# A change to a kernel

A Trainium2 kernel in Tile for eight cores. Each change is traced through the code before it is run; then its result is given, and at the end why.

## The inputs

From the reference program:

~~~python
kernel_name = 'mk_flamingo_gated_d1_seqx_r8_ebb956'
~~~

The reference program's inputs, by name, type and shape, before any split over the cores:

~~~text
x: bfloat16 [32, 100, 128]
ctx_1024: bfloat16 [32, 1444, 128]
g_xattn: bfloat16 [1]
g_ffn: bfloat16 [1]
L0_xattn_Wq: bfloat16 [128, 128]
L0_xattn_Wk: bfloat16 [128, 128]
L0_xattn_Wv: bfloat16 [128, 128]
L0_xattn_Wo: bfloat16 [128, 128]
L0_xattn_bo: bfloat16 [128]
L0_ffn_router_w: bfloat16 [8, 128]
L0_ffn_w1: bfloat16 [8, 128, 256]
L0_ffn_w2: bfloat16 [8, 256, 128]
~~~

## The kernel

This version passes the check below.

~~~python
import numpy as np
from concourse import bass, mybir
F32 = mybir.dt.float32
BF = mybir.dt.bfloat16
ALU = mybir.AluOpType
ACT = mybir.ActivationFunctionType
ENG = mybir.EngineType
CORES = ("core_a", "core_b", "hbm")
NB, T, D, E = 4, 100, 128, 8
NK = 448
def input_shard_spec():
    return {"x": (CORES, None, None), "ctx_1024": (CORES, None, None)}
def kernel(tc, ins, outs):
    nc = tc.nc
    x, ctx, out = ins["x"], ins["ctx_1024"], outs[0]
    SCALE = float(1.0 / np.sqrt(np.float32(8)))
    uid = [0]
    with (
        tc.sbuf_pool(name="sb", bufs=1) as sb,
        tc.psum_pool(name="ps", bufs=1) as ps,
        tc.manual_schedule(engines={ENG.PE, ENG.Activation, ENG.DVE, ENG.Pool, ENG.SP}),
    ):
        def bank(k, shape, dt=F32, nb=1):
            uid[0] += 1
            n = int(np.prod(shape[1:]))
            t = ps.tile(
                [128, nb * (512 if dt == F32 else 1024)], dt, offset=2048 * k, name=f"b{k}_{uid[0]}"
            )
            v = t[0 : shape[0], 0:n]
            if len(shape) == 3:
                v = v.rearrange("p (a b) -> p a b", a=shape[1])
            elif len(shape) == 4:
                v = v.rearrange("p (a b c) -> p a b c", a=shape[1], b=shape[2])
            return v
        def S(shape, dt, nm):
            return sb.tile(shape, dt, name=nm)
        xt = S([T, 2, 2, D], BF, "xt")
        nc.sync.dma_start(
            out=xt[:].rearrange("p h j d -> p h (j d)"),
            in_=x.rearrange("b t d -> (b t d)").rearrange("(h p f) -> p h f", h=2, p=T),
        )
        ct = S([T, 4, D], BF, "ct")
        nc.scalar.dma_start(
            out=ct[:].rearrange("q r d -> q (r d)"),
            in_=ctx[:, 0:T, :].rearrange("b (p r) d -> b p (r d)", r=4),
        )
        wa = {n: S([D, D], BF, "wa" + n) for n in ["Wk", "Wq", "Wv", "Wo"]}
        nc.sync.dma_start(out=wa["Wk"][:], in_=ins["L0_xattn_Wk"][:, :])
        nc.sync.dma_start(out=wa["Wq"][:], in_=ins["L0_xattn_Wq"][:, :])
        nc.scalar.dma_start(out=wa["Wv"][:], in_=ins["L0_xattn_Wv"][:, :])
        gs = S([T, 2], BF, "gs")
        nc.sync.dma_start(out=gs[:, 0:1], in_=ins["g_xattn"][:].partition_broadcast(T))
        nc.sync.dma_start(out=gs[:, 1:2], in_=ins["g_ffn"][:].partition_broadcast(T))
        bo = S([T, D], BF, "bo")
        nc.sync.dma_start(out=bo[:], in_=ins["L0_xattn_bo"][:].partition_broadcast(T))
        rw = S([E, D], BF, "rw")
        nc.sync.dma_start(out=rw[:], in_=ins["L0_ffn_router_w"][:, :])
        nc.sync.dma_start(out=wa["Wo"][:], in_=ins["L0_xattn_Wo"][:, :])
        w1s = S([D, E, 256], BF, "w1s")
        nc.sync.dma_start(out=w1s[:], in_=ins["L0_ffn_w1"].rearrange("e d f -> d e f"))
        w2s = S([128, E, 2, D], BF, "w2s")
        nc.sync.dma_start(
            out=w2s[:].rearrange("p e c d -> p e (c d)"),
            in_=ins["L0_ffn_w2"].rearrange("e (p c) d -> p e (c d)", c=2),
        )
        warm_in = S([128, 512], BF, "warm_in")
        nc.vector.memset(warm_in[:], 0.0)
        def warm(n, k, cols=512):
            w = bank(k, [128, cols])
            for _ in range(n):
                nc.tensor.matmul(w, warm_in[:, 0:128], warm_in[:, 0:cols], start=True, stop=True)
        scr = S([1, 2], F32, "scr")
        nc.vector.memset(scr[:], 0.0)
        nc.scalar.activation(scr[:, 1:2], scr[:, 0:1], ACT.Exp)
        identb = S([128, 128], BF, "identb")
        nc.gpsimd.memset(identb[:], 1.0)
        nc.gpsimd.affine_select(
            identb[:], identb[:], pattern=[[-1, 128]], compare_op=ALU.is_equal, fill=0.0, base=0, channel_multiplier=1
        )
        tri = S([128, 64], BF, "tri")
        nc.vector.memset(tri[:], 1.0)
        for hh in range(2):
            tv = tri[64 * hh : 64 * hh + 64, :]
            nc.gpsimd.affine_select(
                tv, tv, pattern=[[1, 64]], compare_op=ALU.is_ge, fill=0.0, base=0, channel_multiplier=-1
            )
        ntri = S([128, 36], BF, "ntri")
        nc.vector.memset(ntri[:], 0.0)
        for hh in range(2):
            tv = ntri[64 * hh : 64 * hh + 64, :]
            nc.gpsimd.affine_select(
                tv, tv, pattern=[[1, 36]], compare_op=ALU.is_ge, fill=-1e30, base=0, channel_multiplier=-1
            )
        hm3 = S([128, 4, 4], F32, "hm3")
        nc.vector.memset(hm3[:], 1.0)
        nc.gpsimd.affine_select(
            hm3[:], hm3[:], pattern=[[-32, 4], [-8, 4]], compare_op=ALU.is_ge, fill=0.0, base=0, channel_multiplier=1
        )
        nc.gpsimd.affine_select(
            hm3[:], hm3[:], pattern=[[32, 4], [8, 4]], compare_op=ALU.is_ge, fill=0.0, base=7, channel_multiplier=-1
        )
        sts = S([T, 4, 2, 9], F32, "sts")
        nc.vector.memset(sts[:], 0.0)
        nc.vector.memset(sts[:, :, :, 8:9], 128.0 * 1e-5)
        mhalf = S([T, 1], F32, "mhalf")
        nc.vector.memset(mhalf[:], -0.5)
        identf = S([128, 128], F32, "identf")
        nc.vector.tensor_copy(identf[:], identb[:])
        hm = S([128, 4], F32, "hm")
        nc.vector.tensor_reduce(
            hm[:], hm3[:].rearrange("p g j -> p j g"), axis=mybir.AxisListType.X, op=ALU.max
        )
        ctT = S([D, NK], BF, "ctT")
        nc.vector.memset(ctT[:, 400:NK], 0.0)
        vx = S([128, 4, 16, 9], BF, "vx")
        nc.vector.memset(vx[:, :, :, 8:9], 1.0)
        pA = [[S([128, 828], BF, f"pA{h}{g}") for g in range(2)] for h in range(2)]
        pB = [[S([128, 288], BF, f"pB{h}{g}") for g in range(2)] for h in range(2)]
        for h in range(2):
            for g in range(2):
                nc.vector.memset(pA[h][g][:, 800:828], 0.0)
        hTs = [S([128, 2, 428], BF, f"hT{i}") for i in range(3)]
        for i in range(3):
            nc.vector.memset(hTs[i][:, :, 400:428], 0.0)
        def ln_apply(dst, src, mv, rs):
            for j in range(2):
                nc.vector.tensor_scalar(
                    dst[:, j, :], src[:, j, :], mv[:, j, 0:1], rs[:, j : j + 1], ALU.subtract, ALU.mult
                )
        def ln_bn(src, i):
            for j in range(2):
                nc.vector.bn_stats(sts[:, i, j, 0:6], src[:, j, :])
        def ln_agg(i):
            mv = S([T, 2, 2], F32, f"mv{i}")
            for j in range(2):
                nc.vector.bn_aggr(mv[:, j, :], sts[:, i, j, :])
            return mv
        def ln_pow(mv, i):
            rs = S([T, 2], F32, f"rs{i}")
            nc.gpsimd.tensor_tensor(rs[:], mv[:, :, 1], mhalf[:].to_broadcast([T, 2]), ALU.pow)
            return mv, rs
        xc = [S([T, 2, D], BF, f"xc{h}") for h in range(2)]
        def ln_center(h, src, mv):
            for j in range(2):
                nc.vector.tensor_scalar(xc[h][:, j, :], src[:, j, :], mv[:, j, 0:1], None, ALU.subtract)
        def ln_scale(h, dst, rs):
            for j in range(2):
                nc.vector.tensor_scalar(dst[:, j, :], xc[h][:, j, :], rs[:, j : j + 1], None, ALU.mult)
        def wtrans(n, k, eng):
            p = bank(k, [128, D], BF)
            nc.tensor.transpose(p, wa[n][:], identb[:])
            w = S([128, D], BF, n + "T")
            eng(w[:], p)
            return w[:]
        qx = [S([128, 2, 4, T], BF, f"qx{h}") for h in range(2)]
        xn = [S([T, 2, D], BF, f"xn{h}") for h in range(2)]
        def query_T(h, copy):
            px = bank(6, [128, 2, T], BF)
            for j in range(2):
                nc.tensor.transpose(px[:, j, :], xn[h][:, j, :], identb[0:T, 0:T])
            xnT = S([128, 2 * T], BF, f"xnT{h}")
            copy(xnT[:].rearrange("p (t j) -> p j t", j=2), px)
            return xnT
        def q_mm(xnT, k):
            psq = bank(k, [128, 2, T])
            nc.tensor.matmul(psq.rearrange("p b t -> p (b t)"), WqT, xnT[:], start=True, stop=True)
            return psq
        warm(6, 7)
        pst = bank(0, [128, 4, T], BF)
        for r in range(4):
            nc.tensor.transpose(pst[:, r, :], ct[:, r, :], identb[0:T, 0:T])
        nc.scalar.copy(
            ctT[:, 0:400].rearrange("p (b q r) -> p r b q", b=4, r=4), pst.rearrange("p r (b q) -> p r b q", b=4)
        )
        ln_bn(xt[:, 0, :, :], 0)
        ln10 = ln_pow(ln_agg(0), 0)
        ln_bn(xt[:, 1, :, :], 1)
        mv1 = ln_agg(1)
        WkT = wtrans("Wk", 1, nc.vector.tensor_copy)
        ln11 = ln_pow(mv1, 1)
        selg = S([E, 4, 128], BF, "selg")
        nc.gpsimd.memset(selg[:], 1.0)
        nc.gpsimd.affine_select(
            selg[:], selg[:], pattern=[[-1, 4], [0, 128]], compare_op=ALU.is_equal, fill=0.0, base=-4,
            channel_multiplier=1,
        )
        WqT = wtrans("Wq", 2, nc.scalar.copy)
        psk = bank(4, [128, NK])
        nc.tensor.matmul(psk, WkT, ctT[:], start=True, stop=True)
        kT = S([128, NK], BF, "kT")
        nc.scalar.copy(kT[:], psk)
        ln_apply(xn[0], xt[:, 0, :, :], *ln10)
        xnT0 = query_T(0, nc.vector.tensor_copy)
        WvT = wtrans("Wv", 3, nc.scalar.copy)
        ln_apply(xn[1], xt[:, 1, :, :], *ln11)
        rst = S([E, 6], F32, "rst")
        rmv = S([E, 2], F32, "rmv")
        rwc = S([E, D], F32, "rwc")
        rwT = S([D, E], F32, "rwT")
        phg = S([T, 1], F32, "phg")
        warm(1, 7)
        q0a = q_mm(xnT0, 7)
        q0b = q_mm(xnT0, 2)
        psv = bank(5, [128, 2, 2, D])
        for hf in range(2):
            for ab in range(2):
                for bi in range(2):
                    k0 = (2 * hf + bi) * T + 64 * ab
                    nc.tensor.matmul(
                        psv[64 * bi : 64 * bi + 64, hf, ab, :], ctT[:, k0 : k0 + 64], WvT, start=True, stop=True
                    )
        for i in range(2):
            nc.vector.tensor_scalar(qx[0][:, :, i, :], q0a, hm[:, i : i + 1], None, ALU.mult)
        for i in range(2, 4):
            nc.scalar.mul(qx[0][:, :, i, :], q0b, hm[:, i : i + 1])
        xnT1 = query_T(1, nc.vector.tensor_copy)
        nc.vector.bn_stats(rst[:], rw[:])
        tg = S([T, 2], F32, "tg")
        nc.scalar.activation(tg[:], gs[:], ACT.Tanh)
        nc.scalar.copy(vx[:, :, :, 0:8], psv.rearrange("p h a (n d) -> p (h a) n d", d=8))
        def stile(k):
            uid[0] += 1
            return ps.tile([128, 2, 512], F32, offset=2048 * k, name=f"s{uid[0]}")
        def scores(h, gp, which, k):
            s = stile(k)
            for gi in range(2):
                g = 2 * gp + gi
                r = slice(32 * g, 32 * g + 32)
                if which == 1:
                    nc.tensor.matmul(
                        s[:, gi, 0:144].rearrange("p (j t) -> p j t", j=4), identb[:],
                        ntri[:].unsqueeze(1).to_broadcast([128, 4, 36]), start=True, stop=False,
                    )
            for gi in range(2):
                g = 2 * gp + gi
                r = slice(32 * g, 32 * g + 32)
                for bi in range(2):
                    k0 = (2 * h + bi) * T
                    o = slice(64 * bi, 64 * bi + 64)
                    if which == 0:
                        nc.tensor.matmul(
                            s[o, gi, 0:400], kT[r, k0 : k0 + 64],
                            qx[h][r, bi, :, :].rearrange("p j t -> p (j t)"), start=True, stop=True,
                        )
                    else:
                        nc.tensor.matmul(
                            s[o, gi, 0:144], kT[r, k0 + 64 : k0 + 128], qx[h][r, bi, :, 64:T],
                            start=False, stop=True,
                        )
            return s
        def expo(h, gp, which, s):
            n = 400 if which == 0 else 144
            p = (pA if which == 0 else pB)[h][gp]
            nc.scalar.activation(
                p[:, 0 : 2 * n].rearrange("p (g f) -> p g f", g=2), s[:, :, 0:n], ACT.Exp, scale=SCALE
            )
        def mask(h, gp):
            v = pA[h][gp][:, 0:800].rearrange("p (g t) -> p g t", g=8)[:, :, 0:64]
            nc.vector.tensor_tensor(v, v, tri[:].unsqueeze(1).to_broadcast([128, 8, 64]), ALU.mult)
        def pv(h, gp, ab, y):
            for hh in range(8):
                hd = gp * 8 + hh
                for bi in range(2):
                    if ab == 0:
                        rr = slice(64 * bi, 64 * bi + 64)
                        nc.tensor.matmul(
                            y[:, bi, 9 * hd : 9 * hd + 9], pA[h][gp][rr, hh * T : hh * T + 128],
                            vx[rr, 2 * h, hd, :], start=(hd == 0), stop=False,
                        )
                    else:
                        rr = slice(64 * bi, 64 * bi + 36)
                        nc.tensor.matmul(
                            y[64:T, bi, 9 * hd : 9 * hd + 9], pB[h][gp][rr, hh * 36 : hh * 36 + 36],
                            vx[rr, 2 * h + 1, hd, :], start=False, stop=False,
                        )
        def pv_close(h, y):
            for bi in range(2):
                rr = slice(64 * bi, 64 * bi + 64)
                nc.tensor.matmul(
                    y[:, bi, 144:153], pA[h][0][rr, 0:128], vx[rr, 2 * h, 0, :], start=False, stop=True
                )
        rD = S([T, 2, 2, 16], F32, "rD")
        yn = [S([T, 2, D], BF, f"yn{h}") for h in range(2)]
        yT = [S([128, T, 2], BF, f"yT{h}") for h in range(2)]
        x1 = [S([T, 2, D], F32, f"x1{h}") for h in range(2)]
        x2 = [S([T, 2, D], BF, f"x2{h}") for h in range(2)]
        x2T = [S([128, 2, T], BF, f"x2T{h}") for h in range(2)]
        x1F = [S([128, 2, T], F32, f"x1F{h}") for h in range(2)]
        yv = lambda p: p[0:T, :, 0:144].rearrange("p b (h n) -> p b h n", n=9)
        def norm_a(h, pyf):
            nc.vector.reciprocal(rD[:, h, :, :], yv(pyf)[:, :, :, 8])
        def norm_b(h, pyf):
            nc.vector.tensor_tensor(
                yn[h][:].rearrange("p b (n d) -> p b n d", d=8), yv(pyf)[:, :, :, 0:8],
                rD[:, h, :, :].unsqueeze(3).to_broadcast([T, 2, 16, 8]), ALU.mult,
            )
        def y_T(h, k, copy):
            p = bank(k, [128, 2, T], BF)
            for bi in range(2):
                nc.tensor.transpose(p[:, bi, :], yn[h][:, bi, :], identb[0:T, 0:T])
            copy(yT[h][:].rearrange("p t j -> p (t j)"), p.rearrange("p b t -> p (b t)"))
        def wo(h, k):
            p = bank(k, [T, 2, D])
            for j in range(2):
                nc.tensor.matmul(p[:, j, :], yT[h][:, :, j], WoT, start=True, stop=True)
            return p
        def resid(h, p):
            nc.vector.scalar_tensor_tensor(x1[h][:], p, tg[:, 0:1], xb[:, h, :, :], ALU.mult, ALU.add)
        def x1_T(h, k, copy):
            p = bank(k, [128, 2, T])
            for j in range(2):
                nc.tensor.transpose(p[:, j, :], x1[h][:, j, :], identf[0:T, 0:T])
            copy(x1F[h][:], p)
        def x2_T(h, k, copy):
            p = bank(k, [128, 2, T], BF)
            for j in range(2):
                nc.tensor.transpose(p[:, j, :], x2[h][:, j, :], identb[0:T, 0:T])
            copy(x2T[h][:], p)
        rt = [dict(
            m8=S([T, 2, 8], F32, f"m8{h}"), dl=S([T, 2], F32, f"dl{h}"),
            th=S([T, 2], F32, f"th{h}"), s=S([T, 2, E], F32, f"s{h}"), q=S([T, 2, E], F32, f"q{h}"),
        ) for h in range(2)]
        bc = lambda ap: ap.to_broadcast([T, 2, E])
        def logits(h, k):
            lg = bank(k, [T, 2, E])
            for j in range(2):
                nc.tensor.matmul(lg[:, j, :], x1F[h][:, j, :], rwT[:], start=True, stop=True)
            return lg
        def router_a(h, lg, rs):
            r = rt[h]
            for j in range(2):
                nc.vector.max(r["m8"][:, j, :], lg[:, j, :])
            for j in range(2):
                nc.vector.tensor_scalar(
                    r["dl"][:, j : j + 1], r["m8"][:, j, 0:1], r["m8"][:, j, 1:2], rs[:, j : j + 1],
                    ALU.subtract, ALU.mult,
                )
        def router_q(h, lg):
            r = rt[h]
            nc.vector.tensor_tensor(r["s"][:], lg, bc(r["m8"][:, :, 1:2]), ALU.is_ge)
            nc.vector.tensor_tensor(r["q"][:], lg, bc(r["m8"][:, :, 0:1]), ALU.is_equal)
            nc.vector.scalar_tensor_tensor(r["q"][:], r["q"][:], 2.0, r["s"][:], ALU.mult, ALU.subtract)
        def router_pool(h, lg, rs):
            r = rt[h]
            tt = nc.gpsimd.tensor_tensor
            for j in range(2):
                nc.vector.max(r["m8"][:, j, :], lg[:, j, :])
            tt(r["dl"][:], r["m8"][:, :, 0], r["m8"][:, :, 1], ALU.subtract)
            tt(r["dl"][:], r["dl"][:], rs[:], ALU.mult)
            router_b(h)
            nc.vector.tensor_tensor(r["s"][:], lg, bc(r["m8"][:, :, 1:2]), ALU.is_ge)
            nc.vector.tensor_tensor(r["q"][:], lg, bc(r["m8"][:, :, 0:1]), ALU.is_equal)
            tt(r["q"][:], r["q"][:], r["q"][:], ALU.add)
            tt(r["q"][:], r["q"][:], r["s"][:], ALU.subtract)
            tt(r["q"][:], r["q"][:], bc(r["th"][:].unsqueeze(2)), ALU.mult)
            tt(wg[h][:], r["q"][:], r["s"][:], ALU.add)
        def router_b(h):
            r = rt[h]
            nc.scalar.activation(r["th"][:], r["dl"][:], ACT.Tanh, scale=0.5)
        wg = [S([T, 2, E], F32, f"wg{h}") for h in range(2)]
        def router_c(h):
            r = rt[h]
            for j in range(2):
                nc.vector.scalar_tensor_tensor(
                    wg[h][:, j, :], r["q"][:, j, :], r["th"][:, j : j + 1], r["s"][:, j, :], ALU.mult, ALU.add
                )
        wgT = S([E, 2 * T], BF, "wgT")
        gb = S([128, 4, 200], BF, "gb")
        def gate_T(k, copy):
            p = bank(k, [E, 2, T])
            for j in range(2):
                nc.tensor.transpose(p[:, j, :], wg[1][:, j, :], identf[0:T, 0:T])
            copy(wgT[:], p.rearrange("p j t -> p (j t)"))
        def gate_bc(i, k, copy):
            p = bank(k, [128, 2, 200])
            for e in range(2):
                nc.tensor.matmul(p[:, e, :], selg[:, 2 * i + e, :], wgT[:], start=True, stop=True)
            copy(gb[:, 2 * i : 2 * i + 2, :], p)
        def mm1(h, ep):
            p = stile(2 * (ep % 2))
            for ei in range(2):
                for c in range(2):
                    nc.tensor.matmul(
                        p[:, ei, c * 200 : c * 200 + 200],
                        w1s[:, 2 * ep + ei, :].rearrange("p (f c) -> p c f", c=2)[:, c, :],
                        x2T[h][:].rearrange("p j t -> p (j t)"),
                        start=True, stop=True,
                    )
            return p
        def gelu(u, p):
            nc.scalar.activation(hTs[u % 3][:, :, 0:400], p[:, :, 0:400], ACT.Gelu)
        def gate(u, i, n):
            v = hTs[u % 3][:, i % 2 : i % 2 + n, 0:400].rearrange("p e (c t) -> p e c t", c=2)
            g = gb[:, i : i + n, :].unsqueeze(2).to_broadcast([128, n, 2, 200])
            nc.vector.tensor_tensor(v, v, g, ALU.mult)
        def mm2g(u, pa, i):
            h, ep = units[u]
            for c in range(2):
                for j in range(2):
                    o = c * 200 + j * T
                    nc.tensor.matmul(
                        pa[:, j, :], hTs[u % 3][:, i, o : o + 128], w2s[:, 2 * ep + i, c, :],
                        start=False, stop=(u == 7 and i == 1 and c == 1 and j == 1),
                    )
        def mm2(u):
            h, ep = units[u]
            p = bank(4 + u % 2, [128, 2, 2, D])
            for ei in range(2):
                for j in range(2):
                    for c in range(2):
                        o = c * 200 + j * T
                        nc.tensor.matmul(
                            p[:, ei, j, :], hTs[u % 3][:, ei, o : o + 128], w2s[:, 2 * ep + ei, c, :],
                            start=(c == 0), stop=(c == 1),
                        )
            return p
        prod = [S([T, 2, 2, D], BF, f"prod{i}") for i in range(3)]
        ob = [S([T, 256], BF, f"ob{h}") for h in range(2)]
        def comb(u, p):
            h, ep = units[u]
            w = wg[h][:, :, 2 * ep : 2 * ep + 2].rearrange("p j e -> p e j").unsqueeze(3)
            nc.vector.tensor_tensor(prod[u % 3][:], p[0:T], w.to_broadcast([T, 2, 2, D]), ALU.mult)
        def acc(u, pa):
            for ei in range(2):
                nc.tensor.matmul(
                    pa.rearrange("p j d -> p (j d)"), identb[0:T, :],
                    prod[u % 3][:, ei, :, :].rearrange("p j d -> p (j d)"),
                    start=(u % 4 == 0 and ei == 0), stop=(u == 3 and ei == 1),
                )
        def final(h, pa):
            nc.vector.scalar_tensor_tensor(
                ob[h][:].rearrange("p (j d) -> p j d", j=2), pa[0:T], phg[:], x1[h][:], ALU.mult, ALU.add
            )
        every = S([T, 2, 8, 256], BF, "every")
        def send(h):
            ev = every[:, h, :, :]
            with tc.collective(replica_groups=[list(range(8))], shared_outs=[ev], sems=1) as cc:
                (recv,) = cc.sems
                inc = cc.remote_dma_broadcast_einops(ev, ob[h][:], remote_sem=recv, repeat="R p f -> S p R f")
                cc.wait_inc(recv, inc, acquire=[ev])
            dst = out.rearrange("b t d -> (b t d)").rearrange("(r h p f) -> h p r f", r=8, h=2, p=T)
            nc.sync.dma_start(out=dst[h], in_=ev)
        warm(2, 3)
        a00 = scores(0, 0, 0, 0)
        expo(0, 0, 0, a00)
        a01 = scores(0, 1, 0, 2)
        expo(0, 1, 0, a01)
        q1 = q_mm(xnT1, 7)
        qs1 = S([128, 2, T], BF, "qs1")
        nc.vector.tensor_copy(qs1[:], q1)
        b00 = scores(0, 0, 1, 4)
        expo(0, 0, 1, b00)
        for i in range(4):
            nc.vector.tensor_scalar(qx[1][:, :, i, :], qs1[:], hm[:, i : i + 1], None, ALU.mult)
        warm(2, 6)
        b01 = scores(0, 1, 1, 0)
        expo(0, 1, 1, b01)
        WoT = wtrans("Wo", 6, nc.vector.tensor_copy)
        mask(0, 0)
        mask(0, 1)
        bt = S([T, D], F32, "bt")
        xb = S([T, 2, 2, D], F32, "xb")
        nc.gpsimd.tensor_scalar(bt[:], bo[:], tg[:, 0:1], None, ALU.mult)
        nc.gpsimd.tensor_tensor(
            xb[:].rearrange("p h j d -> p (h j) d"), bt[:].unsqueeze(1).to_broadcast([T, 4, D]),
            xt[:].rearrange("p h j d -> p (h j) d"), ALU.add,
        )
        a10 = scores(1, 0, 0, 2)
        expo(1, 0, 0, a10)
        a11 = scores(1, 1, 0, 4)
        expo(1, 1, 0, a11)
        y0 = stile(6)
        for ab in range(2):
            pv(0, 0, ab, y0)
            pv(0, 1, ab, y0)
        pv_close(0, y0)
        b10 = scores(1, 0, 1, 0)
        expo(1, 0, 1, b10)
        b11 = scores(1, 1, 1, 2)
        expo(1, 1, 1, b11)
        nc.vector.bn_aggr(rmv[:], rst[:])
        nc.vector.tensor_scalar(phg[:], tg[:, 1:2], 0.5, None, ALU.mult)
        nc.vector.tensor_scalar(rwc[:], rw[:], rmv[:, 0:1], None, ALU.subtract)
        mask(1, 0)
        norm_a(0, y0)
        norm_b(0, y0)
        mask(1, 1)
        y1 = stile(4)
        pv(1, 0, 0, y1)
        y_T(0, 0, nc.scalar.copy)
        psr = bank(1, [128, E])
        nc.tensor.transpose(psr, rwc[:], identf[0:E, 0:E])
        pv(1, 1, 0, y1)
        o0 = wo(0, 2)
        nc.scalar.activation(scr[:, 1:2], scr[:, 0:1], ACT.Gelu)
        pv(1, 0, 1, y1)
        pv(1, 1, 1, y1)
        pv_close(1, y1)
        nc.vector.tensor_copy(rwT[:], psr)
        resid(0, o0)
        warm(1, 3)
        x1_T(0, 6, nc.scalar.copy)
        warm(3, 3)
        ln_bn(x1[0], 2)
        mv20 = ln_agg(2)
        mv20, rs20 = ln_pow(mv20, 2)
        ln_center(0, x1[0], mv20)
        norm_a(1, y1)
        ln_scale(0, x2[0], rs20)
        norm_b(1, y1)
        x2_T(0, 7, nc.scalar.copy)
        warm(1, 3, 256)
        y_T(1, 3, nc.scalar.copy)
        units = [(h, ep) for h in range(2) for ep in range(4)]
        pH = {}
        pH[0] = mm1(*units[0])
        gelu(0, pH[0])
        o1 = wo(1, 5)
        resid(1, o1)
        pH[1] = mm1(*units[1])
        gelu(1, pH[1])
        lg0 = logits(0, 4)
        router_a(0, lg0, rs20)
        router_b(0)
        x1_T(1, 7, nc.scalar.copy)
        ln_bn(x1[1], 3)
        mv21 = ln_agg(3)
        mv21, rs21 = ln_pow(mv21, 3)
        router_q(0, lg0)
        router_c(0)
        pa = [ps.tile([128, 2, D], F32, offset=2048 * (6 + h), name=f"pa{h}")[:] for h in range(2)]
        pW = {}
        pH[2] = mm1(*units[2])
        gelu(2, pH[2])
        pW[0] = mm2(0)
        comb(0, pW[0])
        lg1 = logits(1, 6)
        lgs = S([T, 2, E], F32, "lgs")
        nc.scalar.copy(lgs[:], lg1)
        pH[3] = mm1(*units[3])
        gelu(3, pH[3])
        ln_apply(x2[1], x1[1], mv21, rs21)
        x2_T(1, 7, nc.scalar.copy)
        pW[1] = mm2(1)
        comb(1, pW[1])
        pH[4] = mm1(*units[4])
        gelu(4, pH[4])
        router_pool(1, lgs, rs21)
        acc(0, pa[0])
        pW[2] = mm2(2)
        comb(2, pW[2])
        pH[5] = mm1(*units[5])
        gelu(5, pH[5])
        acc(1, pa[0])
        pW[3] = mm2(3)
        comb(3, pW[3])
        acc(2, pa[0])
        pH[6] = mm1(*units[6])
        gelu(6, pH[6])
        acc(3, pa[0])
        gate_T(7, nc.scalar.copy)
        pW[4] = mm2(4)
        final(0, pa[0])
        send(0)
        comb(4, pW[4])
        gate_bc(0, 7, nc.scalar.copy)
        pH[7] = mm1(*units[7])
        g7 = lambda i: nc.scalar.activation(hTs[1][:, i, 0:400], pH[7][:, i, 0:400], ACT.Gelu)
        g7(0)
        pW[5] = mm2(5)
        gate(6, 0, 2)
        gate_bc(1, 7, nc.scalar.copy)
        g7(1)
        acc(4, pa[1])
        for i in range(2):
            mm2g(6, pa[1], i)
        comb(5, pW[5])
        gate(7, 2, 1)
        mm2g(7, pa[1], 0)
        acc(5, pa[1])
        gate(7, 3, 1)
        mm2g(7, pa[1], 1)
        final(1, pa[1])
        send(1)
~~~

## The check

Each version is built for the chip and then run in the instruction-level simulator with its race detector on. The run must end, and the outputs must be finite and agree with the reference within bounds. A version can fail by a data race, a semaphore race, a deadlock, NaN or inf, wrong values, a read of memory that it has not written, or a refusal by the build. The simulator fills memory that was never written with NaN and refuses most reads of bytes that still belong to an earlier tile. Tile gives a tile its slot at its first write; tiles of one tag take their slots in the order in which the code first writes them, while other ready work may be reordered; a deadlock over slots is found when the kernel is built. The race detector takes semaphore waits and drains, with what follows from them, as order. Queue order serves between TensorE's matmuls and transposes, except in the row-tile case below; on another engine it does not order a compute instruction's write after an earlier compute instruction's read, whatever the distance. It also counts as data races, when nothing orders them, two engines on one PSUM bank and 32-partition quadrant, reads included; two matmuls from different row tiles of one tiling mode into one bank and quadrant; and two Pool instructions in which different Q7 cores both read or both write the same 16 partitions, the cores being counted from each operand's start partition. A wait on an engine's compute instruction covers its earlier compute instructions. Most reads of SBUF or PSUM bytes last written under another tensor's name are refused, padding included.

## Change 1, to the kernel above

~~~diff
--- before.py
+++ after.py
@@ -455,7 +455,6 @@
         warm(2, 6)
         b01 = scores(0, 1, 1, 0)
         expo(0, 1, 1, b01)
-        WoT = wtrans("Wo", 6, nc.vector.tensor_copy)
         mask(0, 0)
         mask(0, 1)
         bt = S([T, D], F32, "bt")
@@ -470,9 +469,10 @@
         a11 = scores(1, 1, 0, 4)
         expo(1, 1, 0, a11)
         y0 = stile(6)
-        for ab in range(2):
-            pv(0, 0, ab, y0)
-            pv(0, 1, ab, y0)
+        pv(0, 0, 0, y0)
+        pv(0, 0, 1, y0)
+        pv(0, 1, 1, y0)
+        pv(0, 1, 0, y0)
         pv_close(0, y0)
         b10 = scores(1, 0, 1, 0)
         expo(1, 0, 1, b10)
@@ -485,49 +485,55 @@
         norm_a(0, y0)
         norm_b(0, y0)
         mask(1, 1)
+        warm(1, 0)
+        WoT = wtrans("Wo", 1, nc.vector.tensor_copy)
+        y_T(0, 0, nc.scalar.copy)
+        nc.scalar.activation(scr[:, 1:2], scr[:, 0:1], ACT.Gelu)
         y1 = stile(4)
         pv(1, 0, 0, y1)
-        y_T(0, 0, nc.scalar.copy)
-        psr = bank(1, [128, E])
+        psr = bank(2, [128, E])
         nc.tensor.transpose(psr, rwc[:], identf[0:E, 0:E])
+        nc.vector.tensor_copy(rwT[:], psr)
+        warm(1, 3)
         pv(1, 1, 0, y1)
-        o0 = wo(0, 2)
-        nc.scalar.activation(scr[:, 1:2], scr[:, 0:1], ACT.Gelu)
+        o0 = wo(0, 3)
+        resid(0, o0)
         pv(1, 0, 1, y1)
         pv(1, 1, 1, y1)
         pv_close(1, y1)
-        nc.vector.tensor_copy(rwT[:], psr)
-        resid(0, o0)
-        warm(1, 3)
+        warm(1, 2)
         x1_T(0, 6, nc.scalar.copy)
-        warm(3, 3)
         ln_bn(x1[0], 2)
         mv20 = ln_agg(2)
         mv20, rs20 = ln_pow(mv20, 2)
-        ln_center(0, x1[0], mv20)
+        nm20 = S([T, 2], F32, "nm20")
+        nc.vector.tensor_scalar(nm20[:], mv20[:, :, 0], -1.0, None, ALU.mult)
+        for j in range(2):
+            nc.scalar.activation(xc[0][:, j, :], x1[0][:, j, :], ACT.Identity, bias=nm20[:, j : j + 1])
         norm_a(1, y1)
+        norm_b(1, y1)
+        lg0 = logits(0, 7)
+        warm(2, 2)
         ln_scale(0, x2[0], rs20)
-        norm_b(1, y1)
-        x2_T(0, 7, nc.scalar.copy)
-        warm(1, 3, 256)
         y_T(1, 3, nc.scalar.copy)
+        x2_T(0, 6, nc.scalar.copy)
+        router_a(0, lg0, rs20)
+        router_b(0)
+        o1 = wo(1, 5)
+        warm(1, 2)
         units = [(h, ep) for h in range(2) for ep in range(4)]
         pH = {}
         pH[0] = mm1(*units[0])
         gelu(0, pH[0])
-        o1 = wo(1, 5)
+        router_q(0, lg0)
         resid(1, o1)
+        router_c(0)
         pH[1] = mm1(*units[1])
         gelu(1, pH[1])
-        lg0 = logits(0, 4)
-        router_a(0, lg0, rs20)
-        router_b(0)
         x1_T(1, 7, nc.scalar.copy)
         ln_bn(x1[1], 3)
         mv21 = ln_agg(3)
         mv21, rs21 = ln_pow(mv21, 3)
-        router_q(0, lg0)
-        router_c(0)
         pa = [ps.tile([128, 2, D], F32, offset=2048 * (6 + h), name=f"pa{h}")[:] for h in range(2)]
         pW = {}
         pH[2] = mm1(*units[2])
@@ -540,34 +546,34 @@
         pH[3] = mm1(*units[3])
         gelu(3, pH[3])
         ln_apply(x2[1], x1[1], mv21, rs21)
-        x2_T(1, 7, nc.scalar.copy)
         pW[1] = mm2(1)
         comb(1, pW[1])
-        pH[4] = mm1(*units[4])
-        gelu(4, pH[4])
+        x2_T(1, 7, nc.scalar.copy)
         router_pool(1, lgs, rs21)
         acc(0, pa[0])
         pW[2] = mm2(2)
         comb(2, pW[2])
-        pH[5] = mm1(*units[5])
-        gelu(5, pH[5])
+        pH[4] = mm1(*units[4])
+        gelu(4, pH[4])
         acc(1, pa[0])
         pW[3] = mm2(3)
         comb(3, pW[3])
+        pH[5] = mm1(*units[5])
+        gelu(5, pH[5])
         acc(2, pa[0])
-        pH[6] = mm1(*units[6])
-        gelu(6, pH[6])
         acc(3, pa[0])
         gate_T(7, nc.scalar.copy)
         pW[4] = mm2(4)
         final(0, pa[0])
         send(0)
+        pH[6] = mm1(*units[6])
+        gelu(6, pH[6])
         comb(4, pW[4])
         gate_bc(0, 7, nc.scalar.copy)
         pH[7] = mm1(*units[7])
+        pW[5] = mm2(5)
         g7 = lambda i: nc.scalar.activation(hTs[1][:, i, 0:400], pH[7][:, i, 0:400], ACT.Gelu)
         g7(0)
-        pW[5] = mm2(5)
         gate(6, 0, 2)
         gate_bc(1, 7, nc.scalar.copy)
         g7(1)
~~~

### Trace

1. The hunks in order.
 - `WoT = wtrans("Wo", 6, ...)` leaves bank 6.
 - The first head-group products into `y0` (banks 6 and 7) become (0,0,0), (0,0,1), (0,1,1), (0,1,0).
 - New `warm(1, 0)`; `WoT` goes to bank 1; `y_T(0, 0)` moves up; `psr` goes to bank 2 with its copy directly behind; `o0` goes to bank 3; `resid(0, o0)` moves up.
 - The centring of x1[0] moves to ScalarE through a new tile `nm20`.
 - `lg0` moves to bank 7 and earlier; `x2_T(0)` goes to bank 6; `o1` and the router calls move.
 - `x2_T(1, 7)` moves behind `comb(1)`; `mm1`/`gelu` of units 4, 5 and 6 move later; `pW[5]` moves before `g7(0)`.

2. `WoT`. Its only users are the `wo` calls. `wo(0, 3)` and `wo(1, 5)` both come after the new assignment, so the closure finds the name. Bank 1 was half of b10 = `stile(0)`, read by `expo(1, 0, 1, b10)` before this point. Bank 1's next owner is `mm1(*units[0])`, after the DVE copy has been issued. The lifetimes nest in program order.

3. The `y0` order needs the written bits. `start=(hd == 0)` fires only in pv(0,0,0) at hh=0, once per bi, clearing bank 6+bi on all four quadrants (M = 128). hd 1..7 follow on clear bits, columns 9..71, and overwrite. pv(0,0,1) then adds to partitions 64..99 of columns 0..71.
 Now pv(0,1,1) comes first on columns 72..143: `y[64:T, bi, 9 * hd : 9 * hd + 9]` with `start=False`. The bits are clear, so it overwrites 64..99 and sets the bits. The Trainium skill's PSUM page says that setting is per 32-partition quadrant and column, so quadrants 2 and 3 are set, partitions 100..127 included.
 pv(0,1,0) then writes 128 partitions: quadrants 0 and 1 are clear and overwrite, 64..99 add. Is that the right sum? Yes: addition commutes up to rounding, and no later `start=True` touches these banks before `pv_close`, which uses columns 144..152 with `start=False`.

4. What of partitions 100..127 in columns 72..143? By the quadrant rule they add onto whatever lay in the bank. In bank 6 that is old bytes of `px`, or bytes never written (a bf16 `px` of 200 elements covers 100 fp32 columns); in bank 7, old products. Those rows may hold garbage. `yv = lambda p: p[0:T, :, 0:144]` reads only 0..99, and both `norm_a` and `norm_b` go through it. A matmul output row depends on no other row. With element-wise bits these rows are simply overwritten. The residue is that a simulator treating the add as a refused read would stop here; the printed lines do not settle that.

5. Row tiles in `y0`: bank 6 gets bi=0 only (rows 0..63 or 0..35), bank 7 bi=1 only (rows from 64). The new order never mixes bi within a bank, so no row-tile collision.

6. Banks 0, 2 and 3. `warm(1, 0)` and `y_T(0, 0)` follow b10's `expo`; the `yT[0]` copy is on ScalarE before mm1(0) reuses bank 0. `psr` takes bank 2 after b11 (`stile(2)`) was read by `expo(1, 1, 1, b11)`. `nc.vector.tensor_copy(rwT[:], psr)` precedes `warm(1, 2)`. `warm(1, 3)` and `o0` take bank 3; `resid(0, o0)` reads it before `y_T(1, 3)`. mm1(1) at `stile(2)` comes after the ScalarE copy of `yT[1]`. Every reader precedes the next owner's first write.

7. Banks 6 and 7 afterwards. `x1_T(0, 6)` comes after `norm_b(0, y0)`; `x2_T(0, 6)` after the `x1F[0]` copy. `lg0 = logits(0, 7)` reads `x1F[0]` and `rwT`, both written earlier. Readers of `lg0`: `router_a`, then `router_q(0, lg0)` behind gelu(0). The next owner, `x1_T(1, 7)`, stands after mm1(1) and gelu(1), later than `router_q`. Is any `lg0` read left below it? `router_c` reads only q, th and s. None.
 `lg1` in bank 6 is copied to `lgs` before `acc(0, pa[0])` first writes `pa[0]`. `x2_T(1, 7)` is copied out before `gate_T(7)`.

8. ScalarE centring. `nm20` = -mean, written whole on DVE from `mv20[:, :, 0]`. The ScalarE page gives `func(scale * in + bias)` with a [P,1] pointer bias, so Identity yields x1 - mean into bf16 `xc[0]`. `ln_scale(0, x2[0], rs20)` reads `xc[0]` later, after both halves were written, and `rs20` from Pool. Tracked SBUF tiles throughout, `x1[0]` and `nm20` fp32, 8 added bytes of data per partition (32 with the slot's padding).

9. The y1 side: `o1 = wo(1, 5)` reuses bank 5 of `stile(4)`; `norm_a(1, y1)` and `norm_b(1, y1)` both stand before it. mm2(0) takes bank 4 later, mm2(1) bank 5 after `resid(1, o1)`. Consistent.

10. Rotations of three. gelu(4) writes hTs[1] after mm2(1); gelu(5) writes hTs[2] after mm2(2); gelu(6) writes hTs[0] after mm2(3); g7 writes hTs[1] after mm2(4). mm2(5) reads hTs[2] after gelu(5). mm1(4) needs x2T[1], and `x2_T(1, 7)` stands before it. prod: comb(3) writes prod[0] after acc(0), comb(4) prod[1] after acc(1), comb(5) prod[2] after acc(2). mm1(6) takes `stile(0)` after gelu(4); mm1(7) takes `stile(2)` after gelu(5). All first and last trips keep producer before consumer.

11. Could the new order deadlock? With engines following written order, a cycle needs an instruction waiting on something later in the text. Steps 6 to 10 found every wait pointing backward. `send(0)` needs `ob[0]` from `final(0, pa[0])`, still directly before it; gelu(6) moving behind it feeds only unit 6.

12. Weighing: no certain fault was met. The riskiest new access is the accumulate of pv(0,1,0) over quadrant 3, where partitions 100..127 may add onto stale or unwritten words; `p[0:T, ...]` in `yv` keeps them out of every result. A stricter check of that add is the remaining danger. The forecast is a pass.

Verdict before the run: it passes the check (chance of passing: 75 in 100).

### Result

The version read memory that it had not written, or went out of bounds.

~~~text
concourse.bass_interp.WorkerFailure: Worker process crashed during simulation: 1 (exit code 1), 2 (exit code 1), 3 (exit code 1), 4 (exit code 1), 5 (exit code 1), 6 (exit code 1), 7 (exit code 1), 8 (exit code 1)
Worker 1 raised RuntimeError: Attempt to read data for psum tensor s22_367 (id: 22) accessed memory that's potentially conflicting with
- b6_18_338 (line 26, id: 18)
(The other workers' errors are in this exception's `raised`, and on stderr.)
~~~

## Trying a fix

Step 4 described this fault but misnamed the old owner: uid 18 is `warm(2, 6)`, hence `b6_18_338`; uid 22, `s22_367`, is `y0`. The add in partitions 100..127 is the refused read. `pv(0, 1, 0, y0)` must precede `pv(0, 1, 1, y0)`, so its 128 rows first overwrite on clear bits.

~~~diff
--- before.py
+++ after.py
@@ -472,6 +472,6 @@
         pv(0, 0, 0, y0)
         pv(0, 0, 1, y0)
+        pv(0, 1, 0, y0)
         pv(0, 1, 1, y0)
-        pv(0, 1, 0, y0)
         pv_close(0, y0)
         b10 = scores(1, 0, 1, 0)
~~~

In both banks, columns 72..143 now get a 128-partition overwrite before the 36-partition add, whose quadrants keep rows 100..127 out of its output. Columns 0..71 already have that order, as does `y1`. No tile or space is added. The remaining risk is a fault hidden behind this stop, in the moved banks 0 to 3, 6 and 7, the `nm20` centring or the later rotations; their producers and last readers all stand in order, so a pass is likely. Chance of passing: 87 in 100.

The patched version passed the check.

The run confirms that the refused read is gone and that the moved banks, the `nm20` centring and the later rotations pass in this build; none of those hunks was tested alone, and the patched version was not run on a chip. The swap cures the fault and adds no wait. It gives up only the place of `pv(0, 1, 1, y0)` before `pv(0, 1, 0, y0)`. `y1` already writes full height first and needs no mending. The reason given above for the 36-partition add needs a correction: quadrant 3 includes rows 100..127, so its quadrants do not keep them out. The output slice `y[64:T, ...]` does, since it names only partitions 64..99.

## Why change 1 failed

The Trainium skill's PSUM page gives the rule: a matmul write sets the bits of its columns on all 32 partitions of each quadrant it touches, and a later one without `first_mm` adds where the bit is set. An add reads the old word. The check refuses that read when the word was last written under another tensor's name, whether or not the sum is used.

Before the change both ab=0 calls ran first, so columns 0..143 were overwritten on 128 partitions under `y0` before any 36-row call set bits there.

On a chip the stale add would land only in rows 100..127, while `yv` reads `p[0:T, ...]`, so by the code the outputs are unharmed; not run.

The trace in hindsight. Step 4 went wrong. It derived the exact event, that partitions 100..127 "add onto whatever lay in the bank", and then closed on who consumes the rows: "Those rows may hold garbage." The check's own text refuses most reads of bytes "last written under another tensor's name", and the simulator follows the written bits, so the accumulate itself is the read. Step 4 called this unsettled by the printed lines; the stated check settles it. Step 12 repeated the error by letting `yv` close a read that happens earlier, in the matmul.

Step 3 asked only whether the sum is right; the loss of the full-height first write on columns 72..143 was the point.

Step 4 also had the wrong old owner for bank 6: `warm(2, 6)` writes all 512 columns on 128 partitions after the last `px`, so these words were neither `px` bytes nor never written. Its old products in bank 7 (`q1`) fit the code; the message does not test them.

To carry over. When accumulating matmuls of different heights are reordered in one PSUM bank, look at each column and each 32-partition quadrant that they share. A write that covers only part of a quadrant sets the bits for all of it. A later add that covers more of that quadrant then reads the remaining rows, even if nobody uses them, so those rows must already have been written under this tile's name. Heights that differ only by whole quadrants raise no such read where a `start=True` write has first cleared the bits on all the quadrants of the taller write and the earlier write begins and ends on a quadrant boundary.
